# A change to a kernel

A Trainium2 kernel in Tile. Each change is traced through the code before it is run; then its result is given, and at the end why.

## The inputs

The reference program's inputs, by name, type and shape:

~~~text
x: float32 [128, 64, 128]
ctx_1024: float32 [128, 64, 128]
mask_BxSxS2_ik1: int32 [128, 64, 64]
L0_attn_Wqkv_w: float32 [384, 128]
L0_attn_Wqkv_b: float32 [384]
L0_attn_out_w: float32 [128, 128]
L0_attn_out_b: float32 [128]
L0_attn_distance_decay: float32 [1]
L0_xattn_Wq: float32 [128, 128]
L0_xattn_bq: float32 [128]
L0_xattn_Wk: float32 [32, 128]
L0_xattn_bk: float32 [32]
L0_xattn_Wv: float32 [32, 128]
L0_xattn_bv: float32 [32]
L0_xattn_Wo: float32 [128, 128]
L0_xattn_bo: float32 [128]
L0_xattn_ln_g: float32 [128]
L0_xattn_ln_b: float32 [128]
L0_ffn_router_w: float32 [8, 128]
L0_ffn_router_b: float32 [8]
L0_ffn_W: float32 [8, 128, 256]
L0_ffn_V: float32 [8, 128, 256]
L0_ffn_W_out: float32 [8, 256, 128]
L1_attn_Wq: float32 [128, 1024]
L1_attn_Wk: float32 [128, 1024]
L1_attn_Wv: float32 [128, 1024]
L1_attn_Wo: float32 [1024, 128]
L1_attn_bo: float32 [128]
L1_xattn_w_cq: float32 [128]
L1_xattn_b_cq: float32 []
L1_xattn_w_c: float32 [128]
L1_xattn_b_c: float32 []
L1_xattn_w_q: float32 [128]
L1_xattn_b_q: float32 []
L1_xattn_W_l: float32 [128, 512]
L1_xattn_b_l: float32 [128]
L1_ffn_wr: float32 [128, 8]
L1_ffn_br: float32 [8]
L1_ffn_w1: float32 [8, 128, 512]
L1_ffn_b1: float32 [8, 512]
L1_ffn_w2: float32 [8, 512, 128]
L1_ffn_b2: float32 [8, 128]
~~~

## The kernel

This version passes the check below. Parts that the changes do not touch are left out, as marked.

~~~python
from contextlib import ExitStack
import concourse.bass as bass
import concourse.tile as tile
from concourse import mybir
from concourse._compat import with_exitstack
from concourse.masks import make_identity
F32 = mybir.dt.float32
I32 = mybir.dt.int32
U32 = mybir.dt.uint32
AF = mybir.ActivationFunctionType
ALU = mybir.AluOpType
AX = mybir.AxisListType
PSUM = bass.MemoryType.PSUM
DRAM = bass.MemoryType.DRAM
P = 128
S = 64
TS = 4
ST = TS * P
NE = 8
CAP = 256
HID = 256
FF = 512
# ... lines 23 to 33 stand in the diff
def in_turn(*streams):
    streams = list(streams)
    while streams:
# ... lines 37 to 43 stand in the diff
    NST = N // ST
    NBLK = N // BS + NE - 1
    NSLOT = NE * CAP
    const = ctx.enter_context(tc.tile_pool(name="const", bufs=1))
    keep = ctx.enter_context(tc.tile_pool(name="keep", bufs=1))
    dram = ctx.enter_context(tc.tile_pool(name="dram", bufs=1, space=DRAM))
    cst = const.tile([P, consts.shape[1]], F32, name="cst")
    nc.sync.dma_start(cst, consts)
    col = const.tile([P, cols.shape[1]], F32, name="col")
    nc.sync.dma_start(col, cols)
    row = const.tile([P, R_N], F32, name="row")
# ... lines 55 to 57 left out
    ident = const.tile([P, P], F32, name="ident")
    make_identity(nc, ident)
    ones = const.tile([P, P], F32, name="ones")
    nc.vector.memset(ones, 1.0)
    mhalf = const.tile([P, TS], F32, name="mhalf")
    nc.vector.memset(mhalf, -0.5)
    causal = cst[:, C_CAUSAL:C_CAUSAL + S]
    iota8 = cst[:, C_IOTA8:C_IOTA8 + NE]
    upper = cst[:, C_UPPER:C_UPPER + P]
    blkone = cst[:, C_BLKONE:C_BLKONE + P]
    def bc(ap, n):
        return ap.unsqueeze(1).to_broadcast([ap.shape[0], n, ap.shape[1]])
    def last(ap, n):
        return ap.unsqueeze(2).to_broadcast([ap.shape[0], ap.shape[1], n])
# ... lines 72 to 77 left out
    scb = const.tile([P, 1], F32, name="scb")
    nc.vector.tensor_reduce(scb, row[:, R_SC:R_SC + 3], AX.X, ALU.add)
    blkneg = cst[:, C_BLKNEG:C_BLKNEG + P]
    blkb = const.tile([P, P], F32, name="blkb")
    nc.vector.tensor_scalar(blkb, blkneg, scb, None, ALU.add)
    X = keep.tile([P, NT, P], F32, name="X")
    xv = x.rearrange("(t p) d -> p t d", p=P)
# ... lines 85 to 118 stand in the diff
            nc.tensor.transpose(ps[:, t * P:(t + 1) * P], src[:, t, :], ident)
        return ps
    def ranks(pool, psum, oh, carry):
        acc = pool.tile([P, TS + 1, NE], F32, name="acc", bufs=3)
        if carry is None:
            nc.vector.memset(acc[:, 0, :], 0.0)
        else:
# ... lines 126 to 134 stand in the diff
        for t in range(TS):
            nc.tensor.matmul(lp[:, t, :], lhsT=xT[:, t * P:(t + 1) * P], rhs=w, start=True, stop=True)
        lg = pool.tile([P, TS, NE], F32, name="lg")
        nc.vector.tensor_tensor(lg, lp, bc(bias, TS), ALU.add)
        mx = pool.tile([P, TS, NE], F32, name="lmx")
# ... lines 140 to 143 left out
        mf = pool.tile([P, TS, 2], F32, name="lmf")
        nc.vector.tensor_copy(mf, mi[:, :, 0:2])
        return mx, mf
    def one_hot(pool, idx, name):
        oh = pool.tile([P, TS, NE], F32, name=name)
        nc.vector.tensor_tensor(oh, bc(iota8, TS), last(idx, NE), ALU.is_equal)
# ... lines 150 to 159 stand in the diff
        sb = ph.enter_context(tc.tile_pool(name="sbA", bufs=2))
        sm = ph.enter_context(tc.tile_pool(name="smA", bufs=2))
        psc = ph.enter_context(tc.tile_pool(name="pscA", bufs=1, space=PSUM))
        ppj = ph.enter_context(tc.tile_pool(name="ppjA", bufs=2, space=PSUM))
        ppt = ph.enter_context(tc.tile_pool(name="pptA", bufs=2, space=PSUM))
        w = wp.tile([P, wa.shape[1]], F32, name="w")
# ... lines 166 to 185 left out
            pr = ppj.tile([P, P], F32, name=name, tag="pj")
# ... lines 187 to 198 left out
        wg = wp.tile([P, P], F32, name="wg")
        nc.vector.tensor_copy(wg, pw)
        cr2 = wp.tile([P, P], F32, name="cr2")
        nc.vector.tensor_tensor(cr2, times_row(col[:, V_LNB:V_LNB + 1], bo, "pr2"), row[:, R_XBO:R_XBO + P], ALU.add)
        vrow = wp.tile([P, P], F32, name="vrow")
        nc.vector.tensor_copy(vrow, times_row(col[:, V_XBV:V_XBV + 1], wg, "pr3"))
        pcb = ppj.tile([P, 1], F32, name="pcb", tag="pj")
# ... lines 206 to 226 stand in the diff
            qT = sb.tile([P, ST], F32, name="qT", bufs=3)
            nc.scalar.activation(qT, pq, AF.Identity, bias=bias, scale=scale)
            return qT
        def keys(src_T, wk, bias):
            pk = ppj.tile([P, ST], F32, name="pk", tag="pj")
# ... lines 232 to 255 left out
            pt = sb.tile([P, 4, 2, 4, S], F32, name="pt", bufs=4)
# ... lines 257 to 286 left out
            rd = sb.tile([P, 2 * P], F32, name="rd")
            nc.vector.reciprocal(rd, po[:, 1].rearrange("p t k -> p (t k)"))
            nc.vector.tensor_tensor(oT[:, 2 * u * P:2 * (u + 1) * P], po[:, 0].rearrange("p t k -> p (t k)"), rd, ALU.mult)
        def attend8(qT, km, vbd, combine):
            parts = []
            for u in range(TS // 2):
                parts.append(scores8(qT, km, combine, u))
                yield
            oT = sb.tile([P, ST], F32, name="oT")
            for u, pt in enumerate(parts):
# ... lines 297 to 309 stand in the diff
            qT = queries(xT, aq, col[:, V_BQ:V_BQ + 1], 1.0)
            yield
            km = keys(xT, ak, kb1)
            yield
            values(xT, av, vbufs[st % 2])
            ready1[st] = qT, km, vbufs[st % 2]
        def itself(st):
            Xs = X[:, st * TS:(st + 1) * TS, :]
# ... lines 318 to 322 left out
            py = ppj.tile([P, TS, P], F32, name="py", tag="pj")
            for t in range(TS):
                nc.tensor.matmul(py[:, t, :], lhsT=oT[:, t * P:(t + 1) * P], rhs=ao, start=True, stop=True)
            nc.vector.tensor_tensor(Xs, py, Xs, ALU.add)
        def before_crossed(st):
            ts = slice(st * TS, (st + 1) * TS)
            c32 = lp.tile([P, TS, P], F32, name="c32")
# ... lines 330 to 336 stand in the diff
            xT2 = sb.tile([P, ST], F32, name="xT")
            nc.scalar.copy(xT2, transposed(ppj, xn2))
            yield
            qT2 = queries(xT2, bq, qb2, 8.0 ** -0.5)
            km2 = keys(cT, bk, kb2)
            yield
            values(cT, bv, vbufs[2 + st % 2])
            mb = lp.tile([P, TS, S], F32, name="mb", bufs=3)
# ... lines 345 to 347 left out
        def crossed(st):
# ... lines 349 to 361 left out
            py = ppj.tile([P, TS, P], F32, name="py", tag="pj")
# ... lines 363 to 367 left out
                nc.tensor.matmul(pvr[:, t:t + 1], lhsT=sq[:, t * P:(t + 1) * P], rhs=mcol, start=True, stop=True)
            rs2 = sm.tile([P, TS], F32, name="rs2")
            nc.vector.tensor_scalar(rs2, pvr, EPS, None, ALU.add)
            nc.gpsimd.tensor_tensor(out=rs2, in0=rs2, in1=mhalf, op=ALU.pow)
            for t in range(TS):
# ... lines 373 to 381 stand in the diff
            e2 = sm.tile([P, TS], F32, name="e2")
            nc.vector.tensor_tensor(e2, lmx[:, :, 1], lmx[:, :, 0], ALU.subtract)
# ... lines 384 to 391 stand in the diff
            nc.vector.tensor_tensor(oh, oh0, oh1, ALU.add)
            yield
            pr, carry[0] = ranks(sm, ppj, oh, carry[0])
            rk = sm.tile([P, TS, 2], F32, name="rk")
            for k, o in enumerate((oh0, oh1)):
                picked(sm, rk[:, :, k], pr, o)
            sl = sm.tile([P, TS, 2], F32, name="sl")
            nc.vector.tensor_scalar(sl, lmf, float(CAP), -float(NSLOT), ALU.mult, ALU.add)
            nc.vector.tensor_tensor(sl, sl, rk, ALU.add)
# ... lines 401 to 413 stand in the diff
                if 0 <= st < NST:
                    streams.append(part(st))
            in_turn(*streams)
    with ExitStack() as ph:
        sb = ph.enter_context(tc.tile_pool(name="sbB", bufs=2))
        pp = ph.enter_context(tc.tile_pool(name="ppB", bufs=2, space=PSUM))
        NQ = CAP // P
        for e in range(NE):
            wf = fw.tile([P, 2, HID], F32, name="wf")
# ... lines 423 to 433 stand in the diff
            for m in range(HID // P):
                pa = pp.tile([P, CAP], F32, name="pa")
                pb = pp.tile([P, CAP], F32, name="pb")
                nc.tensor.matmul(pa, lhsT=wf[:, 0, m * P:(m + 1) * P], rhs=xeT, start=True, stop=True)
                nc.tensor.matmul(pb, lhsT=wf[:, 1, m * P:(m + 1) * P], rhs=xeT, start=True, stop=True)
                sg = sb.tile([P, CAP], F32, name="sg")
                nc.scalar.activation(sg, pb, AF.Silu)
                nc.vector.tensor_tensor(hT[:, m, :], pa, sg, ALU.mult)
            py = pp.tile([P, NQ, P], F32, name="py")
            for i in range(NQ):
                for m in range(HID // P):
# ... lines 445 to 452 stand in the diff
        lp = ph.enter_context(tc.tile_pool(name="loadC", bufs=2))
        sb = ph.enter_context(tc.tile_pool(name="sbC", bufs=1))
        sb2 = ph.enter_context(tc.tile_pool(name="sbC2", bufs=2))
        sm = ph.enter_context(tc.tile_pool(name="smC", bufs=2))
        pp2 = ph.enter_context(tc.tile_pool(name="pp2C", bufs=4, space=PSUM))
        INNER = wo1.shape[0]
        NCH = INNER // P
        w1 = wp.tile([P, 3, INNER], F32, name="w1")
# ... lines 461 to 465 left out
        def two_banks(name):
            return pp2.tile([P, 2, ST], F32, name=name, tag="p2")
        class OneBank:
            def tile(self, shape, dtype, name, tag=None):
                n = 1
                for k in shape[1:]:
                    n *= k
                whole = two_banks(name)[:, 0, 0:n]
                if len(shape) == 2:
# ... lines 475 to 496 stand in the diff
            for qk in range(2):
                r = sb2.tile([P, 4, 2, ST], F32, name=f"rot{qk}")
                for m in range(4):
                    pp = two_banks("pab")
# ... lines 501 to 525 left out
            pt = sb2.tile([P, 4, 2, 4, S], F32, name="pt")
# ... lines 527 to 553 left out
        def mixed64(st, t, pt, vl):
# ... lines 555 to 569 left out
            ots = sb2.tile([P, 2, 4, P], F32, name="ots", bufs=1)
            nc.scalar.copy(ots, po)
            yield
            py = ppj.tile([P, P], F32, name="py")
            for c in range(NCH):
                nc.tensor.matmul(py, lhsT=ots[:, c // 4, c % 4, :], rhs=wo[:, c, :], start=(c == 0), stop=(c == NCH - 1))
# ... lines 576 to 675 stand in the diff
            ahead = None
            for u in range(TS // 2):
                pt = yield from scores64(u, qr, kr)
                yield
# ... lines 680 to 687 left out
        carry = [None]
        rot = {st: [] for st in range(NST)}
        for st in range(-1, NST + 1):
            streams = []
            if 0 <= st < NST:
                streams.append(attended(st, *rot.pop(st)))
            if st + 1 < NST:
                streams.append(rotated(st + 1, rot[st + 1]))
# ... lines 696 to 767 stand in the diff
            wv = wt[:, 0:FF].rearrange("p (f c) -> p c f", c=FF // P)
            for c in range(FF // P):
# ... lines 770 to 793 stand in the diff
    same = (p[:, None] // S) == (p[None, :] // S)
    f = np.float32
    inv = (f(1.0) / f(10000.0) ** (np.arange(0, S, 2, dtype=f) / f(S))).astype(f)
    ang = (np.arange(S, dtype=f)[:, None] * inv[None, :]).astype(f)
    cos, sin = np.cos(ang).T[p % (S // 2)], np.sin(ang).T[p % (S // 2)]
    rot = [cos, -sin, sin, cos]
    parts = [
        np.where(q >= k, 0.0, NEG), np.abs(q - k), *(a / f(8) for a in rot), *rot,
# ... lines 802 to 808 stand in the diff
    import numpy as np
    g = {k: np.asarray(v) for k, v in inputs.items()}
    E = P
    def by_parity(wt, d):
        return wt.reshape(E, -1, 2, d).transpose(0, 2, 1, 3).reshape(E, -1)
# ... lines 814 to 825 left out
    cols = [qkvb[0:E], qkvb[E:2 * E], qkvb[2 * E:], g["L0_xattn_bq"], shared(g["L0_xattn_bk"]), g["L0_xattn_ln_g"],
            g["L0_xattn_ln_b"], g["L1_xattn_w_cq"], g["L1_xattn_w_c"], g["L1_xattn_w_q"], shared(g["L0_xattn_bv"])]
    rows = [g["L0_attn_out_b"], shared(g["L0_xattn_bv"]), g["L0_xattn_bo"], g["L1_attn_bo"], g["L1_xattn_b_l"],
            g["L0_ffn_router_b"], g["L1_ffn_br"], g["L0_attn_distance_decay"],
            g["L1_xattn_b_cq"].reshape(1), g["L1_xattn_b_c"].reshape(1), g["L1_xattn_b_q"].reshape(1)]
    q1, k1 = g["L1_attn_Wq"], g["L1_attn_Wk"]
# ... lines 832 to 844 stand in the diff
    import concourse.bacc as bacc
    from concourse.bass_utils import run_bass_kernel_spmd
    shape = inputs["x"].shape
    nc = bacc.Bacc("TRN2", target_bir_lowering=False, num_devices=1)
    arrays, args = {}, {}
    for name, a in layouts(inputs).items():
        a = np.ascontiguousarray(a)
        arrays[f"in_{name}"] = a
        args[name] = nc.dram_tensor(f"in_{name}", a.shape, mybir.dt.from_np(a.dtype), kind="ExternalInput").ap()
# ... lines 854 to 858 left out
~~~

## The check

Each version is built for the chip and then run in the instruction-level simulator with its race detector on. The run must end, and the outputs must be finite and agree with the reference within bounds. A version can fail by a data race, a semaphore race, a deadlock, NaN or inf, wrong values, a read of memory that it has not written, or a refusal by the build. The simulator fills memory that was never written with NaN and refuses most reads of bytes that still belong to an earlier tile. Tile gives a tile its slot at its first write; tiles of one tag take their slots in the order in which the code first writes them, while other ready work may be reordered; a deadlock over slots is found when the kernel is built.

## Change 1, to the kernel above

~~~diff
--- before.py
+++ after.py
@@ -23,11 +23,12 @@
 BS = 512
 EPS = 1e-5
 NEG = -1e30
-ROW = 2 * FF + FF // P
+ROW = 2 * FF + FF // P + P
+RW1, RW2 = P + 4, 2 * P + 2
 C_CAUSAL, C_DIST = 0, 64
 C_ROT = 128
 C_BLKNEG, C_BLKONE, C_UPPER = 640, 768, 896
-C_HM, C_IOTA8, C_PIDX, C_M512, C_BLK = 1024, 1028, 1036, 1037, 1053
+C_HM, C_IOTA8, C_PIDX, C_TRI = 1024, 1028, 1036, 1037
 V_BQ, V_BK, V_BV, V_XBQ, V_XBK, V_LNG, V_LNB, V_WCQ, V_WC, V_WQ, V_XBV = range(11)
 R_OB, R_XBV, R_XBO, R_B1O, R_BL, R_RB, R_BR, R_DD, R_SC = 0, 128, 256, 384, 512, 640, 648, 656, 657
 R_N = 660
@@ -37,7 +38,7 @@
         streams = [g for g in streams if next(g, streams) is not streams]
 @with_exitstack
 def decoder_kernel(ctx: ExitStack, tc: tile.TileContext, x, cx, mask, consts, cols, rows, wa, wffn, wouts,
-                   wl1, wo1, wl, wr, wtab, b2, out):
+                   wl1, wo1, wl, wr, wtab, out):
     nc = tc.nc
     N = x.shape[0]
     NT = N // P
@@ -85,34 +86,48 @@
     cxv = cx.rearrange("(t p) d -> p t d", p=P)
     mkv = mask.rearrange("(t p) k -> p t k", p=P)
     outv = out.rearrange("(t p) d -> p t d", p=P)
-    slots = keep.tile([P, NT, 2], I32, name="slots")
-    wts = keep.tile([P, NT, 2], F32, name="wts")
-    eidx = keep.tile([P, NT], F32, name="eidx")
-    erank = keep.tile([P, NT], F32, name="erank")
-    xin = dram.tile([NSLOT, P], F32, name="xin")
-    ysl = dram.tile([NSLOT + 1, P], F32, name="ysl")
-    xs = dram.tile([N, P], F32, name="xs")
-    ids = dram.tile([NE * N, 1], I32, name="ids")
-    ys = dram.tile([NBLK * BS, P], F32, name="ys")
-    with tc.tile_pool(name="zero", bufs=1) as zp:
-        zeros = zp.tile([P, P], F32, name="zeros")
-        nc.vector.memset(zeros, 0.0)
-        izeros = zp.tile([P, NE * N // P], I32, name="izeros")
-        nc.vector.memset(izeros, 0)
-        nc.sync.dma_start(xin.rearrange("(c p) d -> p c d", p=P), bc(zeros, NSLOT // P))
-        nc.sync.dma_start(ysl[NSLOT:NSLOT + 1, :], zeros[0:1, :])
-        nc.sync.dma_start(ids.rearrange("(p c) o -> p (c o)", p=P), izeros)
-    def layernorm(pool, dst, src):
+    xin = dram.tile([NSLOT, RW1], F32, name="xin")
+    ytk = dram.tile([2 * N, P], F32, name="ytk")
+    xsort = dram.tile([NBLK * BS, RW2], F32, name="xsort")
+    tokn = keep.tile([P, NT], F32, name="tokn")
+    tokp = keep.tile([P, NST, TS], F32, name="tokp")
+    with tc.tile_pool(name="toki", bufs=1) as zp:
+        ti = zp.tile([P, NT], I32, name="ti")
+        nc.gpsimd.iota(ti, pattern=[[P, NT]], base=0, channel_multiplier=1)
+        nc.vector.tensor_copy(tokn, ti)
+        tj = zp.tile([P, NST, TS], I32, name="tj")
+        nc.gpsimd.iota(tj, pattern=[[ST, NST], [1, TS]], base=0, channel_multiplier=TS)
+        nc.vector.tensor_copy(tokp, tj)
+    written = {"xin": ([], []), "ytk": ([], []), "xsort": ([], [])}
+    def needs(i, others, reason):
+        for j in others:
+            tc.add_manual_dep(i.ins, j.ins.name, mybir.DependencyInfo(mybir.DependencyClass.Sync, mybir.DependencyReason.DATA),
+                              reason=reason)
+    def fill(table, dst, src):
+        written[table][0].append(nc.sync.dma_start(dst, src))
+    def after(i, table):
+        needs(i, written[table][0] + written[table][1], "rows of the table")
+    def scatter(table, **args):
+        i = nc.gpsimd.indirect_dma_start(**args)
+        needs(i, written[table][0], "rows that are written twice")
+        if written[table][1]:
+            tc.declare_no_dep(i.ins, group=table, reason="each token has a row of its own")
+        tc.add_to_no_dep_group(table, i.ins)
+        written[table][1].append(i)
+    def normed(pool, dst, src):
         st6 = pool.tile([P, TS, 6], F32, name="st6")
         mv = pool.tile([P, TS, 2], F32, name="mv")
-        rs = pool.tile([P, TS], F32, name="rs")
         for t in range(TS):
             nc.vector.bn_stats(st6[:, t, :], src[:, t, :])
             nc.vector.bn_aggr(mv[:, t, :], st6[:, t, :])
+        rs = pool.tile([P, TS], F32, name="rs")
         nc.vector.tensor_scalar(rs, mv[:, :, 1], EPS, None, ALU.add)
         nc.gpsimd.tensor_tensor(out=rs, in0=rs, in1=mhalf, op=ALU.pow)
+        nb = pool.tile([P, TS], F32, name="nb")
+        nc.vector.scalar_tensor_tensor(nb, mv[:, :, 0], -1.0, rs, ALU.mult, ALU.mult)
         for t in range(TS):
-            nc.vector.tensor_scalar(dst[:, t, :], src[:, t, :], mv[:, t, 0:1], rs[:, t:t + 1], ALU.subtract, ALU.mult)
+            nc.scalar.activation(dst[:, t, :], src[:, t, :], AF.Identity, bias=nb[:, t:t + 1], scale=rs[:, t:t + 1])
+        return dst
     def transposed(psum, src):
         ps = psum.tile([P, ST], F32, name="pj", tag="pj")
         for t in range(TS):
@@ -126,9 +141,9 @@
             nc.vector.tensor_copy(acc[:, 0, :], carry)
         for t in range(TS):
             nc.vector.tensor_tensor(acc[:, t + 1, :], acc[:, t, :], oh[:, t, :], ALU.add)
-        pr = psum.tile([P, TS, NE], F32, name="pr", tag="pj")
-        nc.tensor.matmul(pr, lhsT=upper, rhs=oh, start=True, stop=False)
-        nc.tensor.matmul(pr, lhsT=ones, rhs=acc[:, 0:TS, :], start=False, stop=True)
+        pr = psum.tile([P, TS + 1, NE], F32, name="pr", tag="pj")
+        nc.tensor.matmul(pr, lhsT=ones, rhs=acc, start=True, stop=False)
+        nc.tensor.matmul(pr[:, 0:TS, :], lhsT=upper, rhs=oh, start=False, stop=True)
         return pr, acc[:, TS, :]
     def logits_of(pool, psum, xT, w, bias):
         lp = psum.tile([P, TS, NE], F32, name="lp", tag="pj")
@@ -150,10 +165,10 @@
         return oh
     def picked(pool, dst, pr, oh):
         sel = pool.tile([P, TS, NE], F32, name="sel")
-        nc.vector.tensor_tensor(sel, pr, oh, ALU.mult)
+        nc.vector.tensor_tensor(sel, pr[:, 0:TS, :], oh, ALU.mult)
         nc.vector.tensor_reduce(dst, sel, AX.X, ALU.add)
     ffn = ExitStack()
-    fw = ffn.enter_context(tc.tile_pool(name="ffnw", bufs=3))
+    fw = ffn.enter_context(tc.tile_pool(name="ffnw", bufs=2))
     with ExitStack() as ph:
         wp = ph.enter_context(tc.tile_pool(name="wA", bufs=1))
         lp = ph.enter_context(tc.tile_pool(name="loadA", bufs=2))
@@ -206,21 +221,6 @@
         nc.tensor.matmul(pcb, lhsT=cmat, rhs=col[:, V_XBV:V_XBV + 1], start=True, stop=True)
         vcen = wp.tile([P, 1], F32, name="vcen")
         nc.vector.tensor_copy(vcen, pcb)
-        def normed(src):
-            st6 = sm.tile([P, TS, 6], F32, name="st6")
-            mv = sm.tile([P, TS, 2], F32, name="mv")
-            for t in range(TS):
-                nc.vector.bn_stats(st6[:, t, :], src[:, t, :])
-                nc.vector.bn_aggr(mv[:, t, :], st6[:, t, :])
-            rs = sm.tile([P, TS], F32, name="rs")
-            nc.vector.tensor_scalar(rs, mv[:, :, 1], EPS, None, ALU.add)
-            nc.gpsimd.tensor_tensor(out=rs, in0=rs, in1=mhalf, op=ALU.pow)
-            nb = sm.tile([P, TS], F32, name="nb")
-            nc.vector.scalar_tensor_tensor(nb, mv[:, :, 0], -1.0, rs, ALU.mult, ALU.mult)
-            dst = sb.tile([P, TS, P], F32, name="xn", bufs=3)
-            for t in range(TS):
-                nc.scalar.activation(dst[:, t, :], src[:, t, :], AF.Identity, bias=nb[:, t:t + 1], scale=rs[:, t:t + 1])
-            return dst
         def queries(xT, wq, bias, scale):
             pq = ppj.tile([P, ST], F32, name="pq", tag="pj")
             nc.tensor.matmul(pq, lhsT=wq, rhs=xT, start=True, stop=True)
@@ -297,13 +297,29 @@
                 mixed8(oT, pt, vbd, u)
                 yield
             return oT
+        zero = wp.tile([P, P], F32, name="zero")
+        nc.gpsimd.memset(zero, 0.0)
+        none1 = wp.tile([P, RW1], F32, name="none1")
+        nc.vector.memset(none1, 0.0)
+        nc.vector.memset(none1[:, P + 3:P + 4], 2.0 * N)
+        none2 = wp.tile([P, RW2], F32, name="none2")
+        nc.vector.memset(none2, 0.0)
+        nc.vector.memset(none2[:, 2 * P:2 * P + 1], float(N))
+        def fills(st):
+            if st == 0:
+                fill("xin", xin.rearrange("(c p) d -> p c d", p=P), bc(none1, NSLOT // P))
+            n = 2 * N // NST
+            fill("ytk", ytk[st * n:(st + 1) * n, :].rearrange("(p c) d -> p c d", p=P), bc(zero, n // P))
+            for j in range(st, NBLK, NST):
+                fill("xsort", xsort[j * BS:(j + 1) * BS, :].rearrange("(c p) d -> p c d", p=P), bc(none2, BS // P))
         carry = [None]
         ready1, ready2, routed_x = {}, {}, {}
         def before_itself(st):
             ts = slice(st * TS, (st + 1) * TS)
             Xs = X[:, ts, :]
             nc.sync.dma_start(Xs, xv[:, ts, :])
-            xn = normed(Xs)
+            fills(st)
+            xn = normed(sm, sb.tile([P, TS, P], F32, name="xn", bufs=3), Xs)
             yield
             xT = sb.tile([P, ST], F32, name="xT")
             nc.scalar.copy(xT, transposed(ppj, xn))
@@ -330,7 +346,7 @@
             nc.sync.dma_start(c32, cxv[:, ts, :])
             mk = lp.tile([P, TS, S], I32, name="mk")
             nc.sync.dma_start(mk, mkv[:, ts, :])
-            xn2 = normed(X[:, ts, :])
+            xn2 = normed(sm, sb.tile([P, TS, P], F32, name="xn", bufs=3), X[:, ts, :])
             yield
             cT = sb.tile([P, ST], F32, name="cT")
             nc.scalar.copy(cT, transposed(ppj, c32))
@@ -373,9 +389,11 @@
                 nc.vector.scalar_tensor_tensor(Xs[:, t, :], py[:, t, :], rs2[:, t:t + 1], Xs[:, t, :], ALU.mult, ALU.add)
         def routed(st):
             ts = slice(st * TS, (st + 1) * TS)
-            xn3 = normed(X[:, ts, :])
-            yield
-            xT3 = sb.tile([P, ST], F32, name="xT3")
+            r3 = sb.tile([P, TS, RW1], F32, name="r3", bufs=2)
+            xn3 = normed(sm, r3[:, :, 0:P], X[:, ts, :])
+            nc.gpsimd.tensor_copy(r3[:, :, P + 3], tokp[:, st, :])
+            yield
+            xT3 = sb.tile([P, ST], F32, name="xT3", bufs=1)
             nc.scalar.copy(xT3, transposed(ppj, xn3))
             yield
             lmx, lmf = logits_of(sm, ppj, xT3, rw, row[:, R_RB:R_RB + NE])
@@ -384,8 +402,9 @@
             nc.scalar.activation(e2, e2, AF.Exp)
             p1 = sm.tile([P, TS], F32, name="p1")
             nc.vector.tensor_scalar(p1, e2, 1.0, None, ALU.add)
-            nc.vector.reciprocal(wts[:, ts, 0], p1)
-            nc.vector.tensor_tensor(wts[:, ts, 1], e2, wts[:, ts, 0], ALU.mult)
+            nc.vector.reciprocal(r3[:, :, P], p1)
+            nc.vector.tensor_tensor(r3[:, :, P + 1], e2, r3[:, :, P], ALU.mult)
+            nc.vector.tensor_copy(r3[:, :, P + 2], lmf[:, :, 0])
             oh0 = one_hot(sm, lmf[:, :, 0], "oh0")
             oh1 = one_hot(sm, lmf[:, :, 1], "oh1")
             oh = sm.tile([P, TS, NE], F32, name="oh")
@@ -401,13 +420,14 @@
             ok = sm.tile([P, TS, 2], F32, name="ok")
             nc.vector.tensor_scalar(ok, rk, float(CAP), None, ALU.is_lt)
             nc.vector.tensor_tensor(sl, sl, ok, ALU.mult)
-            nc.vector.tensor_scalar(slots[:, ts, :], sl, float(NSLOT), None, ALU.add)
+            slots = sm.tile([P, TS, 2], I32, name="slots")
+            nc.vector.tensor_scalar(slots, sl, float(NSLOT), None, ALU.add)
             yield
             for t in range(TS):
                 for k in range(2):
-                    nc.gpsimd.indirect_dma_start(
-                        out=xin[:], out_offset=bass.IndirectOffsetOnAxis(ap=slots[:, st * TS + t, k:k + 1], axis=0),
-                        in_=xn3[:, t, :], in_offset=None, bounds_check=NSLOT - 1, oob_is_err=False)
+                    scatter(
+                        "xin", out=xin[:], out_offset=bass.IndirectOffsetOnAxis(ap=slots[:, t, k:k + 1], axis=0),
+                        in_=r3[:, t, :], in_offset=None, bounds_check=NSLOT - 1, oob_is_err=False)
         for r in range(-1, NST + 3):
             streams = []
             for part, st in ((itself, r), (crossed, r - 2), (before_itself, r + 1), (before_crossed, r - 1), (routed, r - 3)):
@@ -423,11 +443,20 @@
             nc.sync.dma_start(wf, wffn[:, e].rearrange("v p h -> p v h"))
             wof = fw.tile([P, HID // P, P], F32, name="wof")
             nc.sync.dma_start(wof, wouts[e].rearrange("(m p) d -> p m d", p=P))
-            xe = sb.tile([P, NQ, P], F32, name="xe")
-            nc.sync.dma_start(xe, xin[e * CAP:(e + 1) * CAP, :].rearrange("(c p) d -> p c d", p=P))
+            xe = sb.tile([P, NQ, RW1], F32, name="xe")
+            after(nc.sync.dma_start(xe, xin[e * CAP:(e + 1) * CAP, :].rearrange("(c p) d -> p c d", p=P)), "xin")
             pt = pp.tile([P, CAP], F32, name="pt")
             for i in range(NQ):
-                nc.tensor.transpose(pt[:, i * P:(i + 1) * P], xe[:, i, :], ident)
+                nc.tensor.transpose(pt[:, i * P:(i + 1) * P], xe[:, i, 0:P], ident)
+            w0 = sb.tile([P, NQ], F32, name="w0")
+            nc.vector.scalar_tensor_tensor(w0, xe[:, :, P + 2], float(e), xe[:, :, P], ALU.is_equal, ALU.mult)
+            w1 = sb.tile([P, NQ], F32, name="w1")
+            nc.vector.scalar_tensor_tensor(w1, xe[:, :, P + 2], float(e), xe[:, :, P + 1], ALU.not_equal, ALU.mult)
+            nc.vector.tensor_tensor(w0, w0, w1, ALU.add)
+            k1 = sb.tile([P, NQ], F32, name="k1")
+            nc.vector.tensor_scalar(k1, xe[:, :, P + 2], float(e), float(N), ALU.not_equal, ALU.mult)
+            to = sb.tile([P, NQ], I32, name="to")
+            nc.vector.tensor_tensor(to, k1, xe[:, :, P + 3], ALU.add)
             xeT = sb.tile([P, CAP], F32, name="xeT")
             nc.vector.tensor_copy(xeT, pt)
             hT = sb.tile([P, HID // P, CAP], F32, name="hT")
@@ -445,8 +474,10 @@
                     nc.tensor.matmul(py[:, i, :], lhsT=hT[:, m, i * P:(i + 1) * P], rhs=wof[:, m, :],
                                      start=(m == 0), stop=(m == HID // P - 1))
             ye = sb.tile([P, NQ, P], F32, name="ye")
-            nc.vector.tensor_copy(ye, py)
-            nc.sync.dma_start(ysl[e * CAP:(e + 1) * CAP, :].rearrange("(c p) d -> p c d", p=P), ye)
+            for i in range(NQ):
+                nc.vector.tensor_scalar(ye[:, i, :], py[:, i, :], w0[:, i:i + 1], None, ALU.mult)
+                scatter("ytk", out=ytk[:], out_offset=bass.IndirectOffsetOnAxis(ap=to[:, i:i + 1], axis=0),
+                        in_=ye[:, i, :], in_offset=None, bounds_check=2 * N - 1, oob_is_err=False)
     ffn.close()
     with ExitStack() as ph:
         wp = ph.enter_context(tc.tile_pool(name="wC", bufs=1))
@@ -475,22 +506,31 @@
                     return whole
                 return whole.rearrange("p (a b) -> p a b", a=shape[1])
         ppj = OneBank()
-        wcb = wp.tile([P, P], F32, name="wcb")
-        nc.vector.tensor_scalar(wcb, ones, col[:, V_WC:V_WC + 1], None, ALU.mult)
+        nwc = wp.tile([P, TS, TS], F32, name="nwc")
+        nc.vector.memset(nwc, 0.0)
+        for t in range(TS):
+            nc.vector.tensor_scalar(nwc[:, t, t:t + 1], col[:, V_WC:V_WC + 1], -1.0, None, ALU.mult)
+        lim = wp.tile([P, NE], F32, name="lim")
+        nc.vector.memset(lim, 0.0)
+        offs = wp.tile([P, NE], F32, name="offs")
+        nc.vector.memset(offs, 0.0)
+        used = wp.tile([P, 1], F32, name="used")
+        nc.vector.memset(used, 0.0)
+        tri = cst[:, C_TRI:C_TRI + (NE + 1) * NE].rearrange("p (a b) -> p a b", b=NE)
+        def fed(st):
+            for k in range(2):
+                r = k * N + st * ST
+                after(nc.gpsimd.dma_start(X[:, st * TS:(st + 1) * TS, :], ytk[r:r + ST, :].rearrange("(p t) d -> p t d", t=TS),
+                                          accum_op=ALU.add), "ytk")
         def rotated(st, out):
-            ts = slice(st * TS, (st + 1) * TS)
-            Xs = X[:, ts, :]
-            for t in range(TS):
-                for k in range(2):
-                    n = st * TS + t
-                    gy = lp.tile([P, P], F32, name="gy", bufs=4)
-                    nc.gpsimd.indirect_dma_start(
-                        out=gy, out_offset=None, in_=ysl[:],
-                        in_offset=bass.IndirectOffsetOnAxis(ap=slots[:, n, k:k + 1], axis=0))
-                    nc.vector.scalar_tensor_tensor(X[:, n, :], gy, wts[:, n, k:k + 1], X[:, n, :], ALU.mult, ALU.add)
-            yield
-            xn = sb2.tile([P, TS, P], F32, name="xn")
-            layernorm(sm, xn, Xs)
+            Xs = X[:, st * TS:(st + 1) * TS, :]
+            if st == 0:
+                fed(0)
+            if st + 1 < NST:
+                fed(st + 1)
+            yield
+            xn = normed(sm, sb2.tile([P, TS, P], F32, name="xn"), Xs)
+            yield
             xT = sb2.tile([P, ST], F32, name="xTa")
             nc.scalar.copy(xT, transposed(ppj, xn))
             rot = []
@@ -576,100 +616,124 @@
             n = st * TS + t
             nc.vector.tensor_tensor(X[:, n, :], py, X[:, n, :], ALU.add)
         def crossed(st):
-            ts = slice(st * TS, (st + 1) * TS)
-            Xs = X[:, ts, :]
-            c32 = lp.tile([P, TS, P], F32, name="c32")
-            nc.sync.dma_start(c32, cxv[:, ts, :])
-            xn4 = sb2.tile([P, TS, P], F32, name="xn")
-            layernorm(sm, xn4, Xs)
+            Xs = X[:, st * TS:(st + 1) * TS, :]
+            c2 = lp.tile([P, 2, 2, P], F32, name="c2")
+            for r in range(2):
+                for h in range(2):
+                    k0 = st * ST + (2 * r + h) * P
+                    nc.sync.dma_start(c2[h * S:(h + 1) * S, r], cx[k0:k0 + P, :].rearrange("(b j) d -> j b d", b=2))
+            xn4 = normed(sm, sb2.tile([P, TS, P], F32, name="xn"), Xs)
             yield
             xT4 = sb2.tile([P, ST], F32, name="xT")
             nc.scalar.copy(xT4, transposed(ppj, xn4))
-            cT = sb.tile([P, ST], F32, name="cT", tag="s4")
-            nc.scalar.copy(cT, transposed(ppj, c32))
+            cT = sb.tile([P, 2, 2, P], F32, name="cT", tag="s4")
+            nc.scalar.copy(cT.rearrange("p r b k -> p (r b k)"), transposed(ppj, c2.rearrange("p r b d -> p (r b) d")))
             xw = sb.tile([P, ST], F32, name="xw", tag="s1")
-            nc.vector.tensor_scalar(xw, xT4, col[:, V_WCQ:V_WCQ + 1], col[:, V_WQ:V_WQ + 1], ALU.mult, ALU.add)
-            yield
-            ps = ppj.tile([P, TS, P], F32, name="ps", tag="pj")
-            for t in range(TS):
-                c = slice(t * P, (t + 1) * P)
-                nc.tensor.matmul(ps[:, t, :], lhsT=xw[:, c], rhs=cT[:, c], start=True, stop=False)
-                nc.tensor.matmul(ps[:, t, :], lhsT=xT4[:, c], rhs=wcb, start=False, stop=True)
-            a = sb.tile([P, TS, P], F32, name="a", tag="s3")
-            nc.vector.tensor_tensor(a, ps, bc(blkb, TS), ALU.add)
-            mr = sm.tile([P, TS], F32, name="mr")
-            nc.vector.tensor_reduce(mr, a, AX.X, ALU.max)
-            yield
-            nc.gpsimd.tensor_tensor(out=a, in0=a, in1=last(mr, P), op=ALU.subtract)
-            nc.scalar.activation(a, a, AF.Exp)
+            nc.scalar.activation(xw, xT4, AF.Identity, bias=col[:, V_WQ:V_WQ + 1], scale=col[:, V_WCQ:V_WCQ + 1])
+            yield
+            ps = ppj.tile([P, TS, S], F32, name="ps")
+            for t in range(TS):
+                for b in range(2):
+                    k0 = t * P + b * S
+                    nc.tensor.matmul(ps[b * S:(b + 1) * S, t, :], lhsT=xw[:, k0:k0 + S],
+                                     rhs=cT[:, t // 2, b, (t % 2) * S:(t % 2 + 1) * S], start=True, stop=True)
+            nmx = sm.tile([P, TS], F32, name="nmx")
+            nc.vector.tensor_reduce(nmx, ps, AX.X, ALU.max, negate=True)
+            a = sb.tile([P, TS, S], F32, name="a", tag="s3")
+            for t in range(TS):
+                nc.scalar.activation(a[:, t, :], ps[:, t, :], AF.Exp, bias=nmx[:, t:t + 1])
+            pm = ppj.tile([P, P], F32, name="pm")
+            nc.tensor.matmul(pm[0:TS, :], lhsT=nmx, rhs=ident, start=True, stop=False)
+            for t in range(TS):
+                nc.tensor.matmul(pm[0:TS, :], lhsT=nwc[:, t, :], rhs=xT4[:, t * P:(t + 1) * P], start=False, stop=(t == TS - 1))
+            yield
             ad = sm.tile([P, TS], F32, name="ad")
             nc.vector.tensor_reduce(ad, a, AX.X, ALU.add)
             nc.vector.reciprocal(ad, ad)
-            nc.gpsimd.tensor_tensor(out=a, in0=a, in1=last(ad, P), op=ALU.mult)
-            pm = ppj.tile([P, TS, P], F32, name="pm", tag="pj")
-            for t in range(TS):
-                nc.tensor.matmul(pm[:, t, :], lhsT=mr[:, t:t + 1].to_broadcast([P, P]), rhs=ident, start=True, stop=True)
-            mm = sb.tile([P, TS, P], F32, name="mm", tag="s2")
-            nc.vector.tensor_tensor(mm, pm, bc(blkneg, TS), ALU.add)
-            mb = sm.tile([P, TS], F32, name="mbm")
-            nc.vector.tensor_reduce(mb, mm, AX.X, ALU.max)
-            pb = sm.tile([P, TS], F32, name="pb")
-            nc.vector.tensor_tensor(pb, mr, mb, ALU.subtract)
-            nc.scalar.activation(pb, pb, AF.Exp)
-            yield
-            pd = ppj.tile([P, TS], F32, name="pd", tag="pj")
-            nc.tensor.matmul(pd, lhsT=blkone, rhs=pb, start=True, stop=True)
-            rd = sm.tile([P, TS], F32, name="rd")
-            nc.vector.reciprocal(rd, pd)
-            nc.vector.tensor_tensor(pb, pb, rd, ALU.mult)
-            yield
-            aT = sb.tile([P, ST], F32, name="aT")
-            nc.scalar.copy(aT, transposed(ppj, a))
-            bw = sb.tile([P, TS, P], F32, name="bw", tag="s3")
-            nc.gpsimd.tensor_tensor(out=bw, in0=bc(blkone, TS), in1=last(pb, P), op=ALU.mult)
-            yield
-            pc = ppj.tile([P, TS, P], F32, name="pc", tag="pj")
-            for t in range(TS):
-                nc.tensor.matmul(pc[:, t, :], lhsT=c32[:, t, :], rhs=aT[:, t * P:(t + 1) * P], start=True, stop=True)
+            nc.gpsimd.tensor_tensor(out=a, in0=a, in1=last(ad, S), op=ALU.mult)
+            q4 = sb.tile([P, 2, S], F32, name="q4")[0:TS]
+            nc.vector.tensor_scalar(q4.rearrange("p b k -> p (b k)"), pm[0:TS, :], scb[0:TS], None, ALU.subtract)
+            mn = sm.tile([P, 2], F32, name="mn")[0:TS]
+            nc.vector.tensor_reduce(mn, q4, AX.X, ALU.min)
+            nc.vector.tensor_tensor(q4, last(mn, S), q4, ALU.subtract)
+            nc.scalar.activation(q4, q4, AF.Exp)
+            yield
+            dn = sm.tile([P, 2], F32, name="dn")[0:TS]
+            nc.vector.tensor_reduce(dn, q4, AX.X, ALU.add)
+            nc.vector.reciprocal(dn, dn)
+            nc.vector.tensor_tensor(q4, q4, last(dn, S), ALU.mult)
+            pa = two_banks("pa")
+            for r in range(2):
+                nc.tensor.transpose(pa[:, 0, r * P:(r + 1) * P], a[:, 2 * r:2 * r + 2, :].rearrange("p t k -> p (t k)"), ident)
+            nc.tensor.transpose(pa[:, 1, 0:TS], q4.rearrange("p b k -> p (b k)"), ident[0:TS, 0:TS])
+            aT = sb.tile([P, 2, P], F32, name="aT")
+            nc.scalar.copy(aT.rearrange("p r k -> p (r k)"), pa[:, 0, 0:2 * P])
+            bm = sm.tile([P, TS, 2], F32, name="bm")
+            nc.vector.tensor_tensor(bm, last(pa[:, 1, 0:TS], 2), bc(blkone[:, 0:P:S], TS), ALU.mult)
+            yield
+            pc = two_banks("pc").rearrange("p h (r k) -> p h r k", k=P)
+            for r in range(2):
+                for b in range(2):
+                    for h in range(2):
+                        i = slice(h * S, (h + 1) * S)
+                        nc.tensor.matmul(pc[:, h, r, b * S:(b + 1) * S], lhsT=c2[i, r, b, :], rhs=aT[i, r, b * S:(b + 1) * S],
+                                         start=True, stop=True)
             c2q = sb.tile([P, ST], F32, name="c2q", tag="s1")
-            nc.scalar.copy(c2q, pc.rearrange("p t c -> p (t c)"))
+            nc.scalar.copy(c2q.rearrange("p (r h k) -> p h r k", r=2, h=2), pc[:, :, 0:2])
             e3 = sb.tile([P, ST], F32, name="e3", tag="s2")
             nc.gpsimd.tensor_tensor(out=e3, in0=xT4, in1=c2q, op=ALU.mult)
-            yield
-            pg = ppj.tile([P, TS, P], F32, name="pg", tag="pj")
-            for t in range(TS):
-                nc.tensor.matmul(pg[:, t, :], lhsT=xn4[:, t, :], rhs=bw[:, t, :], start=True, stop=True)
+            pg = ppj.tile([P, 2 * TS], F32, name="pg")
+            for t in range(TS):
+                nc.tensor.matmul(pg[:, 2 * t:2 * t + 2], lhsT=xn4[:, t, :], rhs=bm[:, t, :], start=True, stop=True)
+            yield
             e4 = sb.tile([P, ST], F32, name="e4", tag="s4")
-            nc.vector.tensor_tensor(e4, pg.rearrange("p t c -> p (t c)"), xT4, ALU.mult)
-            yield
-            pz = ppj.tile([P, TS, P], F32, name="pz", tag="pj")
+            nc.vector.tensor_tensor(e4.rearrange("p (b k) -> p b k", k=S), last(pg, S), xT4.rearrange("p (b k) -> p b k", k=S), ALU.mult)
+            nc.gpsimd.tensor_tensor(out=Xs, in0=Xs, in1=bc(row[:, R_BL:R_BL + P], TS), op=ALU.add)
+            yield
+            pz = ppj.tile([P, TS, P], F32, name="pz")
             for t in range(TS):
                 for i, part in enumerate((xT4, c2q, e3, e4)):
                     nc.tensor.matmul(pz[:, t, :], lhsT=part[:, t * P:(t + 1) * P], rhs=wls[:, i, :],
                                      start=(i == 0), stop=(i == 3))
-            nc.gpsimd.tensor_tensor(out=Xs, in0=Xs, in1=bc(row[:, R_BL:R_BL + P], TS), op=ALU.add)
-            nc.vector.tensor_tensor(Xs, pz, Xs, ALU.add)
-            xn5 = sb.tile([P, TS, P], F32, name="xn5", tag="s3")
-            layernorm(sm, xn5, Xs)
+            r5 = sb.tile([P, TS, RW2], F32, name="r5")
+            nc.vector.tensor_tensor(r5[:, :, P:2 * P], pz, Xs, ALU.add)
+            nc.gpsimd.tensor_copy(r5[:, :, 2 * P], tokn[:, st * TS:(st + 1) * TS])
+            xn5 = normed(sm, r5[:, :, 0:P], r5[:, :, P:2 * P])
             yield
             xT5 = sb2.tile([P, ST], F32, name="xT")
             nc.scalar.copy(xT5, transposed(ppj, xn5))
+            yield
             _, lmf = logits_of(sm, ppj, xT5, wrs, row[:, R_BR:R_BR + NE])
-            nc.vector.tensor_copy(eidx[:, ts], lmf[:, :, 0])
+            nc.vector.tensor_copy(r5[:, :, 2 * P + 1], lmf[:, :, 0])
             oh = one_hot(sm, lmf[:, :, 0], "oh0")
+            yield
             pr, carry[0] = ranks(sm, ppj, oh, carry[0])
-            picked(sm, erank[:, ts], pr, oh)
-            nc.sync.dma_start(xs.rearrange("(t p) d -> p t d", p=P)[:, ts, :], xn5)
-            tok = sm.tile([P, TS], I32, name="tok")
-            nc.gpsimd.iota(tok, pattern=[[P, TS]], base=st * ST, channel_multiplier=1)
-            dst = sm.tile([P, TS], F32, name="dst")
-            nc.vector.tensor_scalar(dst, eidx[:, ts], float(N), None, ALU.mult)
-            dsti = sm.tile([P, TS], I32, name="dsti")
-            nc.vector.tensor_tensor(dsti, dst, erank[:, ts], ALU.add)
-            for t in range(TS):
-                nc.gpsimd.indirect_dma_start(
-                    out=ids[:], out_offset=bass.IndirectOffsetOnAxis(ap=dsti[:, t:t + 1], axis=0),
-                    in_=tok[:, t:t + 1], in_offset=None)
+            new = sm.tile([P, NE], F32, name="new")
+            nc.vector.tensor_tensor(new, pr[:, TS, :], lim, ALU.is_gt)
+            pf = sm.tile([P, NE + 1, NE], F32, name="pf")
+            nc.vector.tensor_tensor(pf, tri, bc(new, NE + 1), ALU.mult)
+            pfs = sm.tile([P, NE + 1], F32, name="pfs")
+            nc.vector.tensor_reduce(pfs, pf, AX.X, ALU.add)
+            dif = sm.tile([P, NE], F32, name="dif")
+            nc.vector.scalar_tensor_tensor(dif, pfs[:, 0:NE], used, lim, ALU.add, ALU.subtract)
+            nc.vector.tensor_tensor(dif, dif, offs, ALU.subtract)
+            at = sm.tile([P, TS, NE], F32, name="at")
+            nc.vector.tensor_tensor(at, pr[:, 0:TS, :], bc(lim, TS), ALU.is_ge)
+            nc.vector.tensor_tensor(at, at, bc(dif, TS), ALU.mult)
+            nc.vector.tensor_tensor(at, pr[:, 0:TS, :], at, ALU.add)
+            nc.vector.tensor_tensor(at, at, bc(offs, TS), ALU.add)
+            nc.vector.tensor_tensor(at, at, oh, ALU.mult)
+            to = sm.tile([P, TS], F32, name="to")
+            nc.vector.tensor_reduce(to, at, AX.X, ALU.add)
+            toi = sm.tile([P, TS], I32, name="toi")
+            nc.vector.tensor_copy(toi, to)
+            nc.vector.scalar_tensor_tensor(lim, new, float(BS), lim, ALU.mult, ALU.add)
+            nc.vector.tensor_tensor(dif, dif, new, ALU.mult)
+            nc.vector.tensor_tensor(offs, offs, dif, ALU.add)
+            nc.vector.tensor_tensor(used, used, pfs[:, NE:NE + 1], ALU.add)
+            for t in range(TS):
+                scatter("xsort", out=xsort[:], out_offset=bass.IndirectOffsetOnAxis(ap=toi[:, t:t + 1], axis=0),
+                        in_=r5[:, t, :], in_offset=None)
         def attended(st, xT, qr, kr):
             Xs = X[:, st * TS:(st + 1) * TS, :]
             nc.gpsimd.tensor_tensor(out=Xs, in0=Xs, in1=bc(row[:, R_B1O:R_B1O + P], TS), op=ALU.add)
@@ -696,72 +760,30 @@
             if 0 <= st - 1:
                 streams.append(crossed(st - 1))
             in_turn(*streams)
-        total = keep.tile([P, NE], F32, name="total")
-        nc.vector.tensor_copy(total, carry[0])
     with ExitStack() as ph:
         sm = ph.enter_context(tc.tile_pool(name="smD", bufs=1))
         sb = ph.enter_context(tc.tile_pool(name="sbD", bufs=2))
         wp = ph.enter_context(tc.tile_pool(name="wD", bufs=3))
         pp = ph.enter_context(tc.tile_pool(name="ppD", bufs=2, space=PSUM))
-        pc = pp.tile([P, NE], F32, name="pc", tag="pt")
-        nc.tensor.matmul(pc, lhsT=ones, rhs=total, start=True, stop=True)
-        cnt = sm.tile([P, NE], F32, name="cnt")
-        nc.vector.tensor_copy(cnt, pc)
-        NM = N // BS
-        gt = sm.tile([P, NE, NM], F32, name="gt")
-        nc.vector.tensor_tensor(gt, last(cnt, NM), bc(cst[:, C_M512:C_M512 + NM], NE), ALU.is_gt)
-        nb = sm.tile([P, NE], F32, name="nb")
-        nc.vector.tensor_reduce(nb, gt, AX.X, ALU.add)
-        cum = sm.tile([P, NE + 1], F32, name="cum")
-        nc.vector.memset(cum[:, 0:1], 0.0)
-        for e in range(NE):
-            nc.vector.tensor_tensor(cum[:, e + 1:e + 2], cum[:, e:e + 1], nb[:, e:e + 1], ALU.add)
-        start = sm.tile([P, NE], F32, name="start")
-        nc.vector.tensor_scalar(start, cum[:, 0:NE], float(BS), None, ALU.mult)
-        ge = sm.tile([P, NBLK, NE], F32, name="ge")
-        nc.vector.tensor_tensor(ge, last(cst[:, C_BLK:C_BLK + NBLK], NE), bc(cum[:, 1:NE + 1], NBLK), ALU.is_ge)
-        eb = sm.tile([P, NBLK], F32, name="eb")
-        nc.vector.tensor_reduce(eb, ge, AX.X, ALU.add)
-        nc.vector.tensor_scalar(eb, eb, float(NE - 1), None, ALU.min)
-        ebi = sm.tile([P, NBLK], I32, name="ebi")
-        nc.vector.tensor_copy(ebi, eb)
+        be = sm.tile([P, NBLK], F32, name="be")
+        after(nc.sync.dma_start(be[0:1, :], xsort.rearrange("(j r) d -> r j d", r=BS)[0:1, :, 2 * P + 1]), "xsort")
+        pe = pp.tile([P, NBLK], F32, name="pe", tag="pt")
+        nc.tensor.matmul(pe, lhsT=ones[0:1, :], rhs=be[0:1, :], start=True, stop=True)
         wix = sm.tile([P, NBLK], I32, name="wix")
-        nc.vector.tensor_scalar(wix, eb, float(P), cst[:, C_PIDX:C_PIDX + 1], ALU.mult, ALU.add)
-        sel = sm.tile([P, NT, NE], F32, name="sel")
-        nc.vector.tensor_tensor(sel, bc(iota8, NT), last(eidx, NE), ALU.is_equal)
-        nc.vector.tensor_tensor(sel, sel, bc(start, NT), ALU.mult)
-        pos = sm.tile([P, NT], F32, name="pos")
-        nc.vector.tensor_reduce(pos, sel, AX.X, ALU.add)
-        posi = sm.tile([P, NT], I32, name="posi")
-        nc.vector.tensor_tensor(posi, pos, erank, ALU.add)
-        ohb = sm.tile([P, NBLK, NE], F32, name="ohb")
-        nc.vector.tensor_tensor(ohb, bc(iota8, NBLK), last(eb, NE), ALU.is_equal)
-        nc.vector.tensor_tensor(ohb, ohb, bc(cum[:, 0:NE], NBLK), ALU.mult)
-        off = sm.tile([P, NBLK], F32, name="off")
-        nc.vector.tensor_reduce(off, ohb, AX.X, ALU.add)
-        nc.vector.tensor_tensor(off, cst[:, C_BLK:C_BLK + NBLK], off, ALU.subtract)
-        nc.vector.tensor_scalar(off, off, float(N // BS - 1), float(P), ALU.min, ALU.mult)
-        base = sm.tile([P, NBLK], F32, name="base")
-        nc.vector.tensor_scalar(base, eb, float(N * P // BS), cst[:, C_PIDX:C_PIDX + 1], ALU.mult, ALU.add)
-        lix = sm.tile([P, NBLK], I32, name="lix")
-        nc.vector.tensor_tensor(lix, off, base, ALU.add)
+        nc.vector.tensor_scalar(wix, pe, float(P), cst[:, C_PIDX:C_PIDX + 1], ALU.mult, ALU.add)
+        NQ = BS // P
         for j in range(NBLK):
             wt = wp.tile([P, ROW], F32, name="wt")
             nc.gpsimd.indirect_dma_start(out=wt, out_offset=None, in_=wtab,
                                          in_offset=bass.IndirectOffsetOnAxis(ap=wix[:, j:j + 1], axis=0))
-            bt = wp.tile([P, P], F32, name="bt")
-            nc.gpsimd.indirect_dma_start(out=bt, out_offset=None, in_=b2,
-                                         in_offset=bass.IndirectOffsetOnAxis(ap=ebi[:, j:j + 1], axis=0))
-            xe = wp.tile([P, BS // P, P], F32, name="xe")
-            tb = wp.tile([P, BS // P], I32, name="tb")
-            nc.gpsimd.indirect_dma_start(out=tb, out_offset=None, in_=ids.rearrange("(r i) o -> r (i o)", i=BS // P),
-                                         in_offset=bass.IndirectOffsetOnAxis(ap=lix[:, j:j + 1], axis=0))
-            for i in range(BS // P):
-                nc.gpsimd.indirect_dma_start(out=xe[:, i, :], out_offset=None, in_=xs[:],
-                                             in_offset=bass.IndirectOffsetOnAxis(ap=tb[:, i:i + 1], axis=0))
+            b2 = wt[:, 2 * FF + FF // P:]
+            xe = wp.tile([P, NQ, RW2], F32, name="xe")
+            after(nc.sync.dma_start(xe, xsort[j * BS:(j + 1) * BS, :].rearrange("(p i) d -> p i d", i=NQ)), "xsort")
+            to = wp.tile([P, NQ], I32, name="to")
+            nc.vector.tensor_copy(to, xe[:, :, 2 * P])
             pt = pp.tile([P, BS], F32, name="pt", tag="pt")
-            for i in range(BS // P):
-                nc.tensor.transpose(pt[:, i * P:(i + 1) * P], xe[:, i, :], ident)
+            for i in range(NQ):
+                nc.tensor.transpose(pt[:, i * P:(i + 1) * P], xe[:, i, 0:P], ident)
             xeT = sb.tile([P, BS], F32, name="xeT")
             nc.vector.tensor_copy(xeT, pt)
             hT = sb.tile([P, FF // P, BS], F32, name="hT")
@@ -770,24 +792,18 @@
                 phid = pp.tile([P, BS], F32, name="phid")
                 nc.tensor.matmul(phid, lhsT=wv[:, c, :], rhs=xeT, start=True, stop=True)
                 nc.scalar.activation(hT[:, c, :], phid, AF.Gelu, bias=wt[:, 2 * FF + c:2 * FF + c + 1])
-            py = pp.tile([P, BS // P, P], F32, name="py")
-            for i in range(BS // P):
+            py = pp.tile([P, NQ, P], F32, name="py")
+            for i in range(NQ):
                 for c in range(FF // P):
                     nc.tensor.matmul(py[:, i, :], lhsT=hT[:, c, i * P:(i + 1) * P],
                                      rhs=wt[:, FF + c * P:FF + (c + 1) * P], start=(c == 0), stop=(c == FF // P - 1))
-            ye = sb.tile([P, BS // P, P], F32, name="ye")
-            nc.vector.tensor_tensor(ye, py, bc(bt, BS // P), ALU.add)
-            nc.sync.dma_start(ys[j * BS:(j + 1) * BS, :].rearrange("(p i) d -> p i d", p=P), ye)
-        for st in range(NST):
-            ts = slice(st * TS, (st + 1) * TS)
-            for t in range(TS):
-                n = st * TS + t
-                gy = sb.tile([P, P], F32, name="gy", bufs=6)
-                nc.gpsimd.indirect_dma_start(out=gy, out_offset=None, in_=ys[:],
-                                             in_offset=bass.IndirectOffsetOnAxis(ap=posi[:, n:n + 1], axis=0))
-                nc.vector.tensor_tensor(X[:, n, :], X[:, n, :], gy, ALU.add)
-            nc.sync.dma_start(outv[:, ts, :], X[:, ts, :])
-def constants(n_tokens):
+            ye = sb.tile([P, NQ, P], F32, name="ye")
+            nc.vector.tensor_tensor(ye, py, bc(b2, NQ), ALU.add)
+            nc.vector.tensor_tensor(ye, ye, xe[:, :, P:2 * P], ALU.add)
+            for i in range(NQ):
+                nc.gpsimd.indirect_dma_start(out=out, out_offset=bass.IndirectOffsetOnAxis(ap=to[:, i:i + 1], axis=0),
+                                             in_=ye[:, i, :], in_offset=None, bounds_check=N - 1, oob_is_err=False)
+def constants():
     import numpy as np
     p = np.arange(P)
     q, k = (p % S)[:, None], np.arange(S)[None, :]
@@ -802,7 +818,7 @@
         np.where(same, 0.0, NEG), np.where(same, 1.0, 0.0), np.where(p[:, None] < p[None, :], 1.0, 0.0),
         np.where(((p // 8) % 4)[:, None] == np.arange(4)[None, :], 1.0, 0.0),
         np.broadcast_to(np.arange(NE), (P, NE)), p[:, None],
-        np.broadcast_to(np.arange(16) * BS, (P, 16)), np.broadcast_to(np.arange(n_tokens // BS + NE), (P, n_tokens // BS + NE)),
+        np.broadcast_to((np.arange(NE)[None, :] < np.arange(NE + 1)[:, None]).reshape(1, -1) * BS, (P, (NE + 1) * NE)),
     ]
     return np.ascontiguousarray(np.concatenate([np.asarray(a, np.float32) for a in parts], axis=1))
 def layouts(inputs):
@@ -832,13 +848,14 @@
     wl1 = [by_member(q1), by_member(k1), by_place(g["L1_attn_Wv"])]
     wo1 = g["L1_attn_Wo"].reshape(2, 2, 4, S, E)
     wo1 = np.stack([wo1[0], wo1[1, ::-1]]).transpose(0, 2, 1, 3, 4).reshape(-1, E)
-    tab = [g["L1_ffn_w1"].reshape(NE * P, FF), g["L1_ffn_w2"].reshape(NE * P, FF), g["L1_ffn_b1"].reshape(NE * P, FF // P)]
+    tab = [g["L1_ffn_w1"].reshape(NE * P, FF), g["L1_ffn_w2"].reshape(NE * P, FF), g["L1_ffn_b1"].reshape(NE * P, FF // P),
+           np.repeat(g["L1_ffn_b2"], P, axis=0)]
     return {
         "x": g["x"].reshape(n, E), "cx": g["ctx_1024"].reshape(n, E), "mask": g["mask_BxSxS2_ik1"].reshape(n, S),
-        "consts": constants(n), "cols": np.stack(cols, axis=1), "rows": np.concatenate(rows).reshape(1, -1),
+        "consts": constants(), "cols": np.stack(cols, axis=1), "rows": np.concatenate(rows).reshape(1, -1),
         "wa": np.concatenate(wa, axis=1), "wffn": np.stack([g["L0_ffn_W"], g["L0_ffn_V"]]), "wouts": g["L0_ffn_W_out"],
         "wl1": np.concatenate(wl1, axis=1), "wo1": wo1, "wl": g["L1_xattn_W_l"].T, "wr": g["L1_ffn_wr"],
-        "wtab": np.concatenate(tab, axis=1), "b2": g["L1_ffn_b2"],
+        "wtab": np.concatenate(tab, axis=1),
     }
 def kernel(**inputs):
     import numpy as np
~~~

### Trace

1. The hunks in order.
- Constants: `ROW` grows by 128 to 1156; `RW1` = 132, `RW2` = 258; `C_TRI` replaces `C_M512`, `C_BLK`.
- Signature: `b2` goes.
- Tables: `xin` [2048, 132], `ytk` [2N, 128], `xsort` [NBLK·512, 258]; `tokn`, `tokp` by iota; helpers `fill`, `after`, `scatter`; a shared `normed`.
- `ranks`: `pr` becomes [P, 5, 8], matmul order swapped. `picked` slices it; `fw` bufs 3 to 2.
- The local `normed` goes; `zero`, `none1`, `none2`, `fills` arrive; callers pass their own `xn`.
- `routed`: row tile `r3`, local `slots`, scatters into `xin`.
- Phase B: `w0`, `w1`, `k1`, `to`; scatters into `ytk`.
- Phase C: `nwc`, `lim`, `offs`, `used`, `tri`, `fed`; `rotated` and `crossed` rewritten; scatters into `xsort`.
- Phase D: `be`, `pe`, `wix`, direct loads of `xsort`, scatter into `out`.
- Host side: `tri` constant, `b2` appended to `wtab`.

2. Token numbering. `tokn` uses `pattern=[[P, NT]]`, `channel_multiplier=1`: value p + 128·n, matching `xv` "(t p) d". `tokp` uses `channel_multiplier=TS`: st·512 + 4p + t. `fed` reads `ytk[r:r + ST]` as "(p t) d -> p t d", so row st·512 + 4p + t lands at X[p, st·4 + t]. For st=1, p=3, t=2 both give 526. The two numberings each meet their own reader.

3. Phase B indices. A slot of expert e whose column P+2 equals e takes weight column P and `to` = token; otherwise column P+1 and token + N. Empty slots hold `none1`: index 2N for e=0, 3N for the rest, both above `bounds_check=2 * N - 1`, so skipped. Dropped tokens keep the zero fill: `fills` writes n = 2N/NST = 1024 rows per st, all 2N rows over NST trips. All 132 columns of `r3` are written (0:128 by `normed`, P, P+1, P+2, P+3) before its scatter.

4. Table ordering. Does a scatter overtake a fill? `needs(i, written[table][0], ...)` waits on fills traced so far. The `xin` fill is traced at st=0, r=-1; `routed(0)` runs at r=3. `ytk` and `xsort` fills are all traced in phase A, their scatters in B and C. Readers call `after`, which lists fills and scatters. `declare_no_dep` frees scatters from each other, and steps 3 and 9 show the rows of `ytk` and `xsort` distinct.

5. `fed`. `accum_op=ALU.add` is issued on `nc.gpsimd`; the Trainium skill, "DMA: Bandwidth & Descriptors", ties accumulation to that queue and warns that two accumulates on the same bytes need a wait. Both k write the same slice of the tile `X`, and no `declare_no_dep` covers them, so Tile orders them, and `normed` after them. `fed(0)` runs once, `fed(st+1)` up to NST−1: each slice is fed once.

6. `ranks`. The `ones` matmul with `start=True` writes all 40 columns and sets their bits; the `upper` matmul adds on the first 32. `pr[:, TS, :]` is the inclusive total, equal on all partitions. 40 fp32 fit one bank. Each later vector op takes one PSUM input only.

7. Attention rewrite. X tile t holds batches 2t, 2t+1 of the supertile. `c2[h·64+j, r, b]` = token st·512 + (2r+h)·128 + b·64 + j, so tile t = 2r+h. `cT[:, t//2, b, (t%2)·64:]` picks h = t%2: keys of batch b of tile t. The `ps` matmuls are single groups; a later `start=True` clears bits and not data, by the Trainium skill, "PSUM — Partial Sum Buffer". The row term xn·w_c + biases is constant along keys and cancels in `a`. `pm[t, p]` = −max − xn·w_c, since `nwc[:, t]` is zero outside column t; the group starts with `start=True`. `q4` = pm − scb is the negated logit, and exp(`mn` − q4) is the softmax over the 64 queries. `bm[p,t,b]` masks by `blkone[:, 0:P:S]`, giving `pg` column 2t+b, which matches `e4`'s "(b k)" split.

8. Row tiles in `pc`. h=0 reads partitions 0–63, h=1 reads 64–127: different row tiles. Do they share a bank? `two_banks` is [P, 2, 512] fp32, so h selects the bank, and the hazard is closed by `pc[:, h, r, ...]`. `aT[h·64+j, r, b·64+q]` comes from transposing `a[:, 2r:2r+2]`, matching `c2`. The copy to `c2q` places tile 2r+h at (r h k). In `pa`, scalar reads bank 0 and vector bank 1.

9. Block allocation, for one expert. First supertile, total 60, lim=0: `new`=1, dif = pf+used, rank ≥ 0 gives row rank + base; lim becomes 512, offs = base. Middle, total 400: new=0, ranks < 512, row = rank + offs. Crossing, total 540: rank 520 ≥ 512 gives 520 + base₂ − 512. A supertile adds at most 512, so one new block suffices. Blocks needed are Σ ceil(count/512) ≤ N/512 + 7 = `NBLK`. Each opened block has row 0 written, so `be` holds its expert; unused blocks give expert 0 and index N, skipped. `lim` updates come after their reads on the same tiles.

10. Slots. `p2` has 4 slots. `ps` is released within its segment, `pm` in the next, `pa` within its own, `pc` before `pg` is needed; `crossed` holds at most two at once. `a` has no successor on `s3`; `xw` dies before `c2q`, `cT` before `e4`, `q4` before the next trip. `r3` with 2 buffers serves one `routed` per round. The bodies of `scores64` and `mixed64` are partly left out, so their `p2` holdings cannot be counted. SBUF totals cannot be formed from the printed lines.

11. Phase D, the load of `be`. The source is `xsort.rearrange("(j r) d -> r j d", r=BS)[0:1, :, 2 * P + 1]`, shape [1, NBLK]. The integer index removes the contiguous dimension. The last dimension is j, with step 512·258 = 132096 elements and runs of 4 bytes. The destination `be[0:1, :]` is contiguous. The Trainium skill, "DMA: Bandwidth & Descriptors", says a strided last dimension lowers to one descriptor per element and advises a contiguous one. With NBLK descriptors the engine limit is far off, so the page makes it slow, not illegal. Whether the builder accepts it unmarked, the Trainium skill does not say. Every other new DMA has a contiguous last dimension of 128, 132 or 258 elements.

12. Rest of phase D. `ones[0:1]` broadcasts `be` over partitions; `wix` = 128·e + p indexes `wtab`, whose last 128 columns repeat `b2[e]`. `ye` adds the residual from columns P:2P. The scatters to `out` name each token once, and all N tokens have a row.

13. Weighing. No step found a wrong value, an unwritten read or an unordered access in the printed lines. The open points are the element-wise `be` load, which could meet a refusal at build, space that cannot be summed, and slot pressure in unseen lines; none follows to a failure from what is printed. The riskiest new access is the read of `xsort` after scatters released from mutual ordering, closed by `after(nc.sync.dma_start(...), "xsort")`. The forecast is a pass, with a refusal by the build as the nearest alternative.

Verdict before the run: it passes the check (chance of passing: 52 in 100).

### Result

The version passed the check.

## Why change 1 passed

A near version read memory that it had not written, or went out of bounds:

~~~text
RuntimeError: Attempt to read data for sbuf tensor r5_12631 (id: 1238) accessed memory that's potentially conflicting with
  - vbd3_138 (line 186, id: 26)
~~~

From that version to this one:

~~~diff
--- before.py
+++ after.py
@@ -25,5 +25,5 @@
 NEG = -1e30
 ROW = 2 * FF + FF // P + P
-RW1, RW2 = P + 4, 2 * P + 4
+RW1, RW2 = P + 4, 2 * P + 2
 C_CAUSAL, C_DIST = 0, 64
 C_ROT = 128
~~~

The weakest place was the width of the row tile `r5 = sb.tile([P, TS, RW2], F32, name="r5")`, because the `xsort` scatter reads whole rows: `in_=r5[:, t, :]`. The check's rule, echoed by the message, is that for most reads every byte read must first be written under that tile's name.

The code has four writers: `normed` fills `r5[:, :, 0:P]`, the add of `pz` and `Xs` fills `r5[:, :, P:2 * P]`, the copy of `tokn` fills column `2 * P`, and the copy of `lmf[:, :, 0]` fills column `2 * P + 1`. That is 128 + 128 + 1 + 1 = 258 columns, and `RW1, RW2 = P + 4, 2 * P + 2` makes the row exactly 258 wide.

The near version had `2 * P + 4`, or 260, with the same writers, so columns 258 and 259 of each row had none. Its message reports a read of `r5_12631` over bytes still held by `vbd3_138`, likely a value buffer of phase A, defined in left-out lines. The message does not name the reader; it is likely the scatter, the only printed whole-row read of `r5`. On a chip the stale columns would reach `xsort` and `xe`, where no printed line computes with them (not run).

The trace in hindsight. Steps 4 and 9 carried the forecast: `after` and `needs` order the tables, and the block arithmetic gives distinct rows. The place where the near version broke went unchecked: step 3 counted the 132 columns of `r3`, yet no step counted the 258 of `r5`. Step 4 guessed the meaning of `declare_no_dep`, step 5 assumed that Tile orders the two accumulating DMAs, and step 10 rested on left-out lines. The result settles, for build and simulator, the strided `be` load of step 11, the `p2` slots and the SBUF space.

To carry over. When a change packs several fields into one row tile and a DMA moves the whole row, add up the columns that the writers cover and compare the sum with the width constant, for every such tile.
